# A change to a kernel

A Trainium2 kernel in Tile. Each change is traced through the code before it is run; then its result is given, and at the end why.

## The inputs

The reference program's inputs, by name, type and shape:

~~~text
L0_attn_x: float32 [16, 512, 128]
L0_attn_qkv_w: float32 [384, 128]
L0_attn_qkv_b: float32 [384]
L0_attn_proj_w: float32 [128, 128]
L0_attn_proj_b: float32 [128]
L0_ffn_router_w: float32 [160, 128]
L0_ffn_expert_bias: float32 [160]
L0_ffn_w_gate: float32 [160, 64, 128]
L0_ffn_w_down: float32 [160, 128, 64]
L0_ffn_w_gate_shared: float32 [64, 128]
L0_ffn_w_down_shared: float32 [128, 64]
L0_c: float32 [16, 128]
L0_wmod: float32 [128, 768]
~~~

## The kernel

This version passes the check below.

~~~python
from contextlib import ExitStack
from collections import deque
from types import SimpleNamespace
import concourse.bass as bass
import concourse.tile as tile
from concourse import mybir
from concourse._compat import with_exitstack
FP = mybir.dt.float32
BF = mybir.dt.bfloat16
I32 = mybir.dt.int32
AF = mybir.ActivationFunctionType
ALU = mybir.AluOpType
AX = mybir.AxisListType
PSUM = bass.MemoryType.PSUM
SA, CA, GA, SB, CB, GB = range(6)
NB = 16
S = 512
D = 128
P = 128
NBLK = S // P
H = 16
HD = 8
HP = 32
GH = P // HP
NG = H // GH
NREP = 4
MROW = 96
VW = 168
E = 160
I = 64
NC = E * I // P
GROUPS = (4, 4, 4, 3, 1)
TOPK = 8
FAR = 1e30
LAG = 3
PACE, PACE_SLOTS = 1.3, 0.75
AFTER, LATER, AHEAD, SLACK = 0.8, 3.0, 3.0, 3.0
URGENT = 3
EPS = 1e-5
TOPK_EPS = 1e-9
ROUTED = 2.5
SCALE = HD ** -0.5
def slot_blocks(batches):
    return TOPK * NBLK * batches + NC
NKM = slot_blocks(max(GROUPS))
def spare(batches):
    return 8 if batches > 1 else 6
def heads_of(v):
    return v[:, :, 0 : H * (HD + 1)].rearrange("p n (h e) -> p n h e", e=HD + 1)
@with_exitstack
def block_kernel(ctx: ExitStack, tc: tile.TileContext, t: dict, out: bass.AP):
    nc = tc.nc
    PE, SP = mybir.EngineType.PE, mybir.EngineType.SP
    ctx.enter_context(
        tc.manual_schedule(engines={PE, SP, mybir.EngineType.Activation, mybir.EngineType.DVE})
    )
    const = ctx.enter_context(tc.tile_pool(name="const", bufs=1))
    sb = ctx.enter_context(tc.tile_pool(name="sb", bufs=1))
    now = SimpleNamespace(ps=None, pairs=3)
    steps = Steps()
    vec, act = Counted(nc.vector, steps, "vec"), Counted(nc.scalar, steps, "act")
    def load(name, shape, dt=FP, rows=False, pool=const):
        dst = pool.tile(shape, dt, tag=name, name=name)
        nc.sync.dma_start(out=dst, in_=t[name].partition_broadcast(P) if rows else t[name])
        return dst
    def mm(out_, lhsT, rhs, start=True, stop=True, share=1):
        steps.last = nc.tensor.matmul(out_, lhsT=lhsT, rhs=rhs, start=start, stop=stop).ins
        n = 1
        for d in rhs.shape[1:]:
            n *= d
        steps.work(max(n, 64) * (4 if rhs.dtype == FP else 1) / share / 2400)
    def turned(out_, in_, ident):
        steps.last = nc.tensor.transpose(out_, in_, ident).ins
        steps.work(0.11 if in_.dtype == FP else 0.06)
    xs = {}
    def fetch_x(b):
        xs[b] = sb.tile([P, NBLK, D], FP, tag="x", name="x", bufs=5)
        nc.sync.dma_start(out=xs[b], in_=t["x"][b].rearrange("(n p) d -> p n d", p=P))
    fetch_x(0)
    with tc.tile_pool(name="pmod", bufs=1, space=PSUM) as pp, tc.tile_pool(
        name="smod", bufs=1
    ) as sp:
        mod = modulation(nc, t, const, pp, sp)
        wproj = load("wprojT", [D, D])
        bv, bproj = load("bv", [D, 1], pool=sp), load("bproj", [D, 1], pool=sp)
        bias_e = load("bias_e", [1, E], pool=sp)
        gated = const.tile([D, NB], FP, tag="gated", name="gated")
        pb_ = pp.tile([D, 1], FP)
        mm(pb_, wproj, bv)
        nc.vector.tensor_tensor(bproj, pb_, bproj, ALU.add)
        nc.vector.tensor_scalar(gated, mod[:, GA, :], bproj, None, ALU.mult)
        bias3 = const.tile([3, E], BF, tag="bias3", name="bias3")
        three_ = sp.tile([1, 3, E], BF)
        nc.vector.tensor_copy(three_[:, 0, :], bias_e)
        nc.vector.tensor_tensor(bias_e, bias_e, three_[:, 0, :], ALU.subtract)
        nc.vector.tensor_copy(three_[:, 1, :], bias_e)
        nc.vector.tensor_tensor(three_[:, 2, :], bias_e, three_[:, 1, :], ALU.subtract)
        for i in range(3):
            nc.sync.dma_start(out=bias3[i : i + 1, :], in_=three_[:, i, :])
    attn = ExitStack()
    sa = attn.enter_context(tc.tile_pool(name="attn", bufs=1))
    now.ps = attn.enter_context(tc.tile_pool(name="attn_ps", bufs=1, space=PSUM))
    c = SimpleNamespace(
        ident=load("ident", [P, P]),
        wqk=load("wqk", [D, 2, 2, D], pool=sa),
        bqk=load("bqk", [D, 2, 2], pool=sa),
        turn=load("turn", [D, 2, S], pool=sa),
        wv=load("wvT", [D, D], pool=sa),
        identb=load("identb", [P, P], BF),
        mask_q=load("mask_q", [P, 2, P], BF, pool=sa),
        mask_k=load("mask_k", [P, 2, P], BF, pool=sa),
        wproj=wproj,
        onesb=load("onesb", [P, P], BF),
    )
    def load_rest():
        c.wrout = load("wroutT", [D, E])
        c.wgs = load("wgsT", [D, I])
        c.wds = load("wdsT", [I, D])
        c.ones = load("ones", [P, 1])
        c.earlier = load("earlier", [P, P], BF)
        c.high = load("high", [P, E])
        c.half = load("half", [2, P], BF)
        c.many = load("many", [1, P], BF)
        c.pairs = load("pairs", [NC, 2, NC])
        c.spread = load("spread", [NC, 2, E])
        c.table = load("table", [P, 2, NKM])
    eps = const.tile([P, 1], FP, tag="eps", name="eps")
    nc.vector.memset(eps, EPS)
    minus = const.tile([P, 1], FP, tag="minus", name="minus")
    nc.vector.memset(minus, -1.0)
    zeros = const.tile([P, 2, D], FP, tag="zeros", name="zeros")
    nc.vector.memset(zeros, 0.0)
    def bank2():
        return now.ps.tile([P, 2, S], FP, tag="s", name="s", bufs=now.pairs)
    def bank(shape=None, dt=FP):
        return now.ps.tile(shape or [P, S], dt, tag="o", name="o", bufs=1)
    stat = const.tile([P, 2, NB * NBLK, 2], FP, tag="stat", name="stat")
    def moments(kind, b, blocks):
        for j in blocks:
            six = sb.tile([P, 6], FP, tag="six", name="six", bufs=2)
            vec.bn_stats(six, xs[b][:, j, :])
            vec.bn_aggr(stat[:, kind, b * NBLK + j, :], six)
    def invert(kind, b):
        s = stat[:, kind, b * NBLK : (b + 1) * NBLK, 1]
        act.activation(s, s, AF.Ln, bias=eps)
        act.activation(s, s, AF.Exp, scale=-0.5)
    def offsets(kind, b):
        m = stat[:, kind, b * NBLK : (b + 1) * NBLK, 0]
        s = stat[:, kind, b * NBLK : (b + 1) * NBLK, 1]
        vec.scalar_tensor_tensor(m, m, -1.0, s, ALU.mult, ALU.mult)
    def normalize(y, kind, b):
        for j in range(NBLK):
            n = b * NBLK + j
            act.activation(
                y[:, j, :],
                xs[b][:, j, :],
                AF.Identity,
                bias=stat[:, kind, n, 0:1],
                scale=stat[:, kind, n, 1:2],
            )
    NO_SYNC = mybir.DependencyInfo(mybir.DependencyClass.NoSync, mybir.DependencyReason.DATA)
    SYNC = mybir.DependencyInfo(mybir.DependencyClass.Sync, mybir.DependencyReason.DATA)
    behind = []
    def in_order(ins):
        if behind:
            tc.add_manual_dep(ins, behind[-1].name, NO_SYNC, reason="order of issue")
        behind.append(ins)
    def paced(ins):
        if steps.last is not None:
            tc.add_manual_dep(ins, steps.last.name, SYNC, reason="pace")
        in_order(ins)
    def side(op, *args):
        in_order(getattr(nc.gpsimd, op)(*args).ins)
        return LATER
    reps = []
    for i in range(NREP):
        pair = [
            sa.tile([P, GH, S], BF, tag=f"{side_}rep{i}", name=f"{side_}rep{i}") for side_ in "qk"
        ]
        for rep in pair:
            (in_order(nc.gpsimd.memset(rep, 0.0).ins) if i else nc.vector.memset(rep, 0.0))
        ones_ = pair[1][MROW : MROW + 3]
        (in_order(nc.gpsimd.memset(ones_, 1.0).ins) if i else nc.vector.memset(ones_, 1.0))
        reps.append(pair)
    vs = [sa.tile([P, NBLK, VW], FP, tag=f"v{i}", name=f"v{i}") for i in range(3)]
    for v in vs:
        in_order(nc.gpsimd.memset(v, 0.0).ins)
        in_order(nc.gpsimd.memset(heads_of(v)[:, :, :, HD : HD + 1], 1.0).ins)
    parts = [tc.dram_tile([2, NG, 3 * HD, GH * S], BF, name=f"parts{i}") for i in range(3)]
    done = {}
    def prepare(b):
        for j in range(0, NBLK, 2):
            moments(0, b, (j, j + 1))
            yield
        invert(0, b)
        yield
        offsets(0, b)
        yield
        xn = sa.tile([P, NBLK, D], FP, tag="xn", name="xn")
        normalize(xn, 0, b)
        yield
        pt = bank2()[:, 0, :]
        for j in range(NBLK):
            turned(pt[:, j * P : (j + 1) * P], xn[:, j, :], c.ident)
        hT = sa.tile([D, S], FP, tag="hT", name="hT")
        act.activation(
            hT, pt, AF.Identity, bias=mod[:, SA, b : b + 1], scale=mod[:, CA, b : b + 1]
        )
        for work in (rotate(b, 0, hT), rotate(b, 1, hT), values(b, hT)):
            steps.add(3, work, AFTER)
        yield
    def rotate(b, side_, hT):
        pq = bank2()
        rot = sa.tile([P, 2, S], FP, tag="rot", name="rot", bufs=2)
        for n in range(2):
            mm(pq[:, n, :], c.wqk[:, n, side_, :], hT)
        for n in range(2):
            vec.scalar_tensor_tensor(
                rot[:, n, :],
                pq[:, n, :],
                c.bqk[:, n, side_ : side_ + 1],
                c.turn[:, n, :],
                ALU.add,
                ALU.mult,
            )
        yield
        r = rot[:, 0, :]
        vec.tensor_tensor(r, r, rot[:, 1, :], ALU.add)
        three = sa.tile([P, 3, S], BF, tag="three", name="three", bufs=2)
        act.copy(three[:, 0, :], r)
        yield
        yield side("tensor_tensor", r, r, three[:, 0, :], ALU.subtract)
        act.copy(three[:, 1, :], r)
        yield
        yield side("tensor_tensor", three[:, 2, :], r, three[:, 1, :], ALU.subtract)
        to = parts[b % 3]
        for i in range(3):
            if side_ == 0:
                out_ = to[0].rearrange("g (d i) t -> (g d) i t", i=3)[:, i, :]
            else:
                out_ = to[1][:, HD * i : HD * (i + 1), :]
            nc.sync.dma_start(out=out_, in_=three[:, i, :])
        done[b] = done.get(b, 0) + 1
    def values(b, hT):
        pv = bank2()[:, 0, :].rearrange("p (j d) -> p j d", d=D)
        for j in range(NBLK):
            mm(pv[:, j, :], hT[:, j * P : (j + 1) * P], c.wv)
        act.copy(
            heads_of(vs[b % 3])[:, :, :, 0:HD], pv.rearrange("p j (h d) -> p j h d", d=HD)
        )
        done[b] = done.get(b, 0) + 1
        yield
    def fetch(gg):
        b, g = divmod(gg, NG)
        q, k = (rep[0 : 9 * HD].rearrange("r h t -> r (h t)") for rep in reps[gg % NREP])
        of = parts[b % 3]
        nc.sync.dma_start(out=k, in_=of[1, g].unsqueeze(1).broadcast_to([3 * HD, 3, GH * S]))
        for j in range(3):
            nc.sync.dma_start(out=q[3 * HD * j : 3 * HD * (j + 1)], in_=of[0, g])
    def scores(gg, heads, spans, keys):
        q, k = reps[gg % NREP]
        s = bank2().rearrange("p a t -> p (a t)").rearrange("p (h t) -> p h t", h=len(heads))
        n_bank = len(heads) // 2
        for a, h in enumerate(heads):
            for m, (i, c0) in enumerate(spans):
                first = m == 0 and a % n_bank == 0
                blk = slice(i * P, (i + 1) * P)
                if keys:
                    mm(s[:, a, c0 : c0 + S - P * i], k[:, h, blk], q[:, h, i * P : S], first, False)
                else:
                    n = P * (i + 1)
                    mm(
                        s[:, a, c0 : c0 + n], q[0:MROW, h, blk], k[0:MROW, h, 0:n], first, False
                    )
        mask = c.mask_k if keys else c.mask_q
        for a in range(2):
            if len(heads) == 4:
                c0 = 0 if keys else P
                mm(s[:, 2 * a : 2 * a + 2, c0 : c0 + P], c.identb, mask, False, True)
            elif len(spans) == 2:
                c0 = 0 if keys else 2 * P
                to = s[:, a, c0 : c0 + 2 * P].rearrange("p (n t) -> p n t", n=2)
                mm(to, c.identb, mask, False, True)
            else:
                c0 = 0 if keys else S - P
                mm(s[:, a, c0 : c0 + P], c.identb, mask[:, 0, :], False, True)
        return s
    mins = {}
    def maxima(gg, heads, spans):
        if gg not in mins:
            mins[gg] = sa.tile([P, NBLK, GH], FP, tag="mins", name="mins", bufs=3)
        s = scores(gg, heads, spans, False)
        for i, c0 in spans:
            vec.tensor_reduce(
                mins[gg][:, i, heads.start : heads.stop],
                s[:, :, c0 : c0 + P * (i + 1)],
                AX.X,
                ALU.max,
                negate=True,
            )
    MAXIMA = (
        (range(0, 2), ((3, 0),)),
        (range(2, 4), ((3, 0),)),
        (range(0, 2), ((2, 0), (0, 3 * P))),
        (range(2, 4), ((2, 0), (0, 3 * P))),
        (range(0, 4), ((1, 0),)),
    )
    def shift(gg):
        m = mins.pop(gg)
        ms = sa.tile([P, NBLK, 3, GH], BF, tag="ms", name="ms", bufs=2)
        vec.tensor_copy(ms[:, :, 0, :], m)
        vec.tensor_tensor(m, m, ms[:, :, 0, :], ALU.subtract)
        vec.tensor_copy(ms[:, :, 1, :], m)
        vec.tensor_tensor(ms[:, :, 2, :], m, ms[:, :, 1, :], ALU.subtract)
        yield "o"
        pm = bank([3 * GH, S], BF)
        for j in range(NBLK):
            turned(pm[:, j * P : (j + 1) * P], ms[:, j].rearrange("p i h -> p (i h)"), c.identb)
        mT = sa.tile([3 * GH, S], BF, tag="mT", name="mT", bufs=2)
        act.copy(mT, pm)
        nc.sync.dma_start(out=reps[gg % NREP][0][MROW : MROW + 3], in_=mT)
        shifted.add(gg)
    shifted = set()
    WEIGHTS = {0: (0, 0), 3: (1, 0), 1: (1, P), 2: (2, 0)}
    EXPS = (
        (range(0, 2), ((0, 0),)),
        (range(2, 4), ((0, 0),)),
        (range(0, 2), ((3, 0), (1, P))),
        (range(2, 4), ((3, 0), (1, P))),
        (range(0, 4), ((2, 0),)),
    )
    pts = [
        sa.tile([P, GH, n], FP, tag=f"pT{i}", name=f"pT{i}") for i, n in enumerate((S, S, 2 * P))
    ]
    def exponentials(gg, heads, spans):
        s = scores(gg, heads, spans, True)
        pT = pts[WEIGHTS[spans[0][0]][0]]
        act.activation(pT[:, heads.start : heads.stop, :], s, AF.Exp, scale=SCALE)
    def weighted(gg, i, av):
        b, g = divmod(gg, NG)
        which, c0 = WEIGHTS[i]
        for r in range(GH):
            at = (GH * g + r) * (HD + 1)
            mm(
                av[HP * r : HP * (r + 1), i * P : S],
                vs[b % 3][:, i, at : at + HP],
                pts[which][:, r, c0 : c0 + S - P * i],
                i == 0,
                i == 2,
                share=GH,
            )
    def collect(g, avs, att):
        pt = bank()
        for j in range(NBLK):
            turned(pt[:, j * P : (j + 1) * P], avs[:, j * P : (j + 1) * P], c.ident)
        wide_ = pt.rearrange("p (j h d) -> p j h d", j=NBLK, d=HP)
        rs = sb.tile([P, NBLK, GH], FP, tag="rs", name="rs")
        vec.reciprocal(rs, wide_[:, :, :, HD])
        n = HD * GH
        vec.tensor_tensor(
            att[:, :, g * n : (g + 1) * n].rearrange("p j (h d) -> p j h d", d=HD),
            wide_[:, :, :, 0:HD],
            rs.unsqueeze(3).broadcast_to([P, NBLK, GH, HD]),
            ALU.mult,
        )
    def project(b, att):
        pt = bank2()[:, 0, :]
        for j in range(NBLK):
            turned(pt[:, j * P : (j + 1) * P], att[:, j, :], c.ident)
        aT = sb.tile([D, S], FP, tag="gT", name="aT")
        act.copy(aT, pt)
        yield
        py = bank2()[:, 0, :]
        mm(py, c.wproj, aT)
        yT = sb.tile([D, S], FP, tag="gT", name="yT")
        act.activation(
            yT, py, AF.Identity, bias=gated[:, b : b + 1], scale=mod[:, GA, b : b + 1]
        )
        yield
        pt = bank2()[:, 0, :]
        for j in range(NBLK):
            turned(pt[:, j * P : (j + 1) * P], yT[:, j * P : (j + 1) * P], c.ident)
        vec.tensor_tensor(xs[b], xs[b], pt.rearrange("p (j d) -> p j d", d=D), ALU.add)
        nc.sync.dma_start(out=rest[b], in_=xs[b])
    rest = [tc.dram_tile([P, NBLK, D], FP, name=f"rest{b}") for b in range(NB)]
    rows = [tc.dram_tile([P, NBLK, D], FP, name=f"rows{b}") for b in range(NB)]
    keys = [tc.dram_tile([P, NBLK, E], FP, name=f"keys{b}") for b in range(NB)]
    chosen = [tc.dram_tile([P, NBLK, E], BF, name=f"chosen{b}") for b in range(NB)]
    somes = const.tile([1, len(GROUPS)], I32, tag="somes", name="somes")
    class Group:
        def __init__(self, g):
            self.g, self.size, self.first = g, GROUPS[g], sum(GROUPS[:g])
            self.tb = NBLK * self.size
            self.nk = slot_blocks(self.size)
            self.nq = self.nk // 4
            self.idx = sb.tile([P, self.tb, TOPK], I32, tag=f"idx{g}", name="idx")
            self.pid = sb.tile([1, self.nq, 9], I32, tag=f"pid{g}", name="pid")
            self.some = somes[:, g : g + 1]
            self.m, self.before = [], []
            self.hide = tc.dram_tile([2, self.nk * P], BF, name=f"hide{g}")
            self.xg = tc.dram_tile([self.nk * P, D], FP, name=f"xg{g}")
            self.yg = tc.dram_tile([self.nk * P, D], FP, name=f"yg{g}")
        def clear(self, k):
            to = self.xg
            if k < 0:
                to, k = self.yg[4 * P * (self.nq - spare(self.size)) :, :], -4 - k
            view = to.rearrange("(p n) d -> p n d", p=P)[:, k : k + 4, :]
            nc.sync.dma_start(
                out=view.rearrange("p (a n) d -> p a n d", a=2),
                in_=zeros.unsqueeze(1).broadcast_to([P, 2, 2, D]),
            )
    def route(gr, i):
        b = gr.first + i
        for j in range(0, NBLK, 2):
            moments(1, b, (j, j + 1))
            yield
        invert(1, b)
        pr = bank2()[:, 0, 0 : 2 * D].rearrange("p (n d) -> p n d", d=D)
        for n, kind in enumerate((SB, CB)):
            mm(pr[:, n, :], mod[:, kind, b : b + 1].broadcast_to([D, P]), c.ident)
        row = sb.tile([P, 2, D], FP, tag="row", name="row")
        act.copy(row, pr)
        yield
        offsets(1, b)
        yield
        h = sb.tile([P, NBLK, D], FP, tag="h", name="h")
        normalize(h, 1, b)
        xs.pop(b)
        yield
        full = [P, NBLK, D]
        side("tensor_tensor", h, h, row[:, 1:2, :].broadcast_to(full), ALU.mult)
        yield side("tensor_tensor", h, h, row[:, 0:1, :].broadcast_to(full), ALU.add) + 1.5
        nc.sync.dma_start(out=rows[b], in_=h)
        pt = bank2()[:, 0, :]
        for j in range(NBLK):
            turned(pt[:, j * P : (j + 1) * P], h[:, j, :], c.ident)
        hT = sb.tile([D, S], FP, tag="hT2", name="hT2")
        act.copy(hT, pt)
        yield
        pl = bank2()[:, :, 0 : 2 * E]
        for j in range(NBLK):
            to = pl[:, j // 2, j % 2 * E : (j % 2 + 1) * E]
            mm(to, hT[:, j * P : (j + 1) * P], c.wrout, j % 2 == 0, False)
            mm(to, c.onesb[0:3, :], bias3, False, j % 2 == 1)
        key = sb.tile([P, NBLK, E], FP, tag="prob", name="prob")
        act.activation(
            key.rearrange("p (a j) e -> p a (j e)", a=2), pl, AF.Exp, scale=-1.0
        )
        act.activation(key, key, AF.Identity, bias=minus, scale=-1.0)
        yield
        nc.sync.dma_start(out=keys[b], in_=key)
        top = sb.tile([P, NBLK, TOPK], FP, tag="top", name="top")
        marked = sb.tile([P, NBLK, E], FP, tag="marked", name="marked")
        for j in range(NBLK):
            vec.max(top[:, j, :], key[:, j, :])
            vec.match_replace(
                out=marked[:, j, :],
                in_to_replace=top[:, j, :],
                in_values=key[:, j, :],
                imm_value=1.0,
            )
            if j % 2:
                yield
        m = sb.tile([P, NBLK, E], BF, tag="m", name="m", bufs=max(GROUPS) + 2)
        vec.tensor_scalar(m, marked, 0.0, None, ALU.is_gt)
        nc.sync.dma_start(out=chosen[b], in_=m)
        gr.m.append(m)
        yield
        before = sb.tile([P, E], BF, tag="before", name="before", bufs=max(GROUPS) + 3)
        if i == 0:
            vec.memset(before, 0.0)
            gr.before.append(before)
            before = sb.tile([P, E], BF, tag="before", name="before", bufs=max(GROUPS) + 3)
        two = sb.tile([P, 2, E], BF, tag="two", name="two")
        vec.tensor_tensor(two, m[:, 0:2, :], m[:, 2:4, :], ALU.add)
        vec.tensor_tensor(two[:, 0, :], two[:, 0, :], two[:, 1, :], ALU.add)
        vec.tensor_tensor(before, gr.before[-1], two[:, 0, :], ALU.add)
        gr.before.append(before)
    def place(gr):
        tmp = lambda shape, dt, tag: sb.tile(shape, dt, tag=tag, name=tag)
        nk = gr.nk
        pc = bank2()[:NC, 0, 0:2]
        for a in range(2):
            mm(
                pc[:, a : a + 1],
                gr.before[-1].rearrange("p (k a) -> p a k", a=2)[:, a, :],
                c.onesb[:, 0:1],
            )
        num = tmp([NC, 6], FP, "num")
        whole = tmp([NC, 1], I32, "whole")
        vec.tensor_copy(num[:, 0:1], pc[:, 0:1])
        vec.tensor_tensor(num[:, 1:2], num[:, 0:1], pc[:, 1:2], ALU.add)
        vec.tensor_scalar(whole, num[:, 1:2], float(P - 1), None, ALU.add)
        vec.tensor_scalar(whole, whole, 7, None, ALU.arith_shift_right)
        vec.tensor_scalar(num[:, 2:3], whole, 1.0, None, ALU.max)
        blocks, slots = c.table[:, 0, :nk], c.table[:, 1, :nk]
        yield
        pe = bank2()[:NC, 0, 0:2]
        for a in range(2):
            mm(pe[:, a : a + 1], c.pairs[:, a, :], num[:, 2:3])
        edge = tmp([NC, 2], FP, "edge")
        vec.tensor_copy(edge, pe)
        vec.tensor_scalar(num[:, 3:4], edge[:, 0:1], float(P), None, ALU.mult)
        vec.tensor_tensor(num[:, 4:5], num[:, 0:1], num[:, 3:4], ALU.add)
        vec.tensor_tensor(num[:, 5:6], num[:, 1:2], num[:, 3:4], ALU.add)
        yield
        pb = bank2()[0:1, 0, 0:E]
        for n, col in enumerate((3, 0)):
            mm(pb, num[:, col : col + 1], c.spread[:, n, :], n == 0, n == 1)
        first = tmp([1, 2, E], I32, "first")
        digits = tmp([1, 2, E], BF, "digits")
        vec.tensor_scalar(first[:, 0, :], pb, 1.0, None, ALU.add)
        vec.tensor_scalar(first[:, 1, :], first[:, 0, :], 255, None, ALU.bitwise_and)
        vec.tensor_scalar(first[:, 0, :], first[:, 0, :], 8, None, ALU.logical_shift_right)
        vec.tensor_copy(digits, first)
        yield
        pair = tmp([NC, 2, NKM], FP, "of")
        ended, of = pair[:, 0, :nk], pair[:, 1, :nk]
        vec.tensor_scalar(ended, blocks[:NC, :], edge[:, 1:2], None, ALU.is_ge)
        vec.tensor_scalar(of, blocks[:NC, :], edge[:, 0:1], None, ALU.is_ge)
        vec.tensor_tensor(of, of, ended, ALU.subtract)
        yield
        pp_ = bank2()[0:1, 0, 0:nk]
        mm(pp_, c.ones[:NC, :], ended)
        pid = gr.pid[:, : gr.nq, :]
        four = pp_.rearrange("o (q j) -> o q j", j=4)
        n0 = nk - 4 * spare(gr.size)
        vec.tensor_scalar(gr.some, pp_[:, n0 : n0 + 1], float(NC), None, ALU.is_lt)
        vec.tensor_scalar(pid[:, :, 1:5], four, float(NC - 1), None, ALU.min)
        vec.tensor_scalar(pid[:, :, 0:1], four[:, :, 0:1], float(NC - 4), None, ALU.min)
        vec.tensor_tensor(
            pid[:, :, 5:9],
            pid[:, :, 1:5],
            pid[:, :, 0:1].broadcast_to([1, gr.nq, 4]),
            ALU.subtract,
        )
        yield
        for i in range(gr.size):
            m = gr.m[i]
            eight = tmp([P, NBLK, TOPK], FP, "eight")
            key = tmp([P, NBLK, E], FP, "key")
            pk = bank2()[:, :, 0 : 2 * E]
            for j in range(NBLK):
                terms = [(c.onesb, gr.before[i]), (c.earlier, m[:, j, :])]
                terms += [(c.onesb, m[:, e, :]) for e in range(j)]
                terms += [(c.many, digits[:, 0, :]), (c.onesb[0:1, :], digits[:, 1, :])]
                for n, (w, r) in enumerate(terms):
                    to = pk[:, j // 2, j % 2 * E : (j % 2 + 1) * E]
                    mm(to, w, r, j % 2 == 0 and n == 0, j % 2 == 1 and n == len(terms) - 1)
            vec.tensor_tensor(
                key.rearrange("p (a j) e -> p a (j e)", a=2),
                pk,
                m.rearrange("p (a j) e -> p a (j e)", a=2),
                ALU.mult,
            )
            yield
            for j in range(NBLK):
                vec.max(eight[:, j, :], key[:, j, :])
            yield
            at = gr.idx[:, NBLK * i : NBLK * (i + 1), :]
            low = tmp([P, 2, NBLK, TOPK], I32, "low")
            vec.tensor_scalar(at, eight, 1.0, None, ALU.subtract)
            vec.tensor_scalar(low[:, 0], at, P - 1, 2, ALU.bitwise_and, ALU.logical_shift_left)
            vec.tensor_scalar(low[:, 1], at, 7, 3, ALU.logical_shift_right, ALU.bitwise_and)
            vec.tensor_scalar(at, at, -4 * P, None, ALU.bitwise_and)
            vec.tensor_tensor(at, at, low[:, 0], ALU.add)
            vec.tensor_tensor(at, at, low[:, 1], ALU.add)
            scatters.append((gr, i))
            yield
        yield "o"
        lim = tmp([P, NKM, 2], FP, "lim")[:, :nk, :]
        for a in range(2):
            pl = bank([P, nk])
            mm(pl, num[:, 4 + a : 5 + a].broadcast_to([NC, P]), of)
            vec.tensor_tensor(lim[:, :, a], pl, slots, ALU.is_gt)
            yield "o"
        vec.tensor_tensor(lim[:, :, 1], lim[:, :, 1], lim[:, :, 0], ALU.subtract)
        flat = tmp([P, 2 * NKM], BF, "flat")[:, : 2 * nk]
        vec.tensor_scalar(
            flat, lim.rearrange("p n a -> p (n a)"), 1.0, FAR, ALU.subtract, ALU.mult
        )
        yield "o"
        pa = bank([P, -(-2 * NKM // P) * P], BF)
        for n, c0 in enumerate(range(0, 2 * nk, P)):
            k = min(P, 2 * nk - c0)
            turned(pa[:k, n * P : (n + 1) * P], flat[:, c0 : c0 + k], c.identb)
            hide = sb.tile([P, P], BF, tag="hide", name="hide", bufs=2)
            vec.tensor_copy(hide[:k], pa[:k, n * P : (n + 1) * P])
            for a in range(2):
                nc.sync.dma_start(
                    out=gr.hide[a, c0 * I : (c0 + k) * I].rearrange("(n s) -> n s", s=P),
                    in_=hide[a:k:2],
                )
        yield
    scatters = deque()
    next_rows = deque()
    def look_ahead():
        if scatters:
            gr, i = scatters.popleft()
            h = sb.tile([P, NBLK, D], FP, tag="hs", name="hs", bufs=2)
            nc.sync.dma_start(out=h, in_=rows[gr.first + i])
            next_rows.append((gr, i, h))
    def scattering():
        while True:
            while not next_rows:
                look_ahead()
                yield None
            gr, i, h = next_rows.popleft()
            look_ahead()
            for j in range(NBLK):
                for k in range(TOPK):
                    s = nc.gpsimd.indirect_dma_start(
                        out=gr.xg,
                        out_offset=bass.IndirectOffsetOnAxis(
                            ap=gr.idx[:, NBLK * i + j, k : k + 1], axis=0
                        ),
                        in_=h[:, j, :],
                        in_offset=None,
                    ).ins
                    tc.declare_no_dep(s, group=f"scatter{gr.g}", reason="every slot once")
                    tc.add_to_no_dep_group(f"scatter{gr.g}", s)
                    paced(s)
                    left[gr.g] -= 1
                    yield s
    left = [GROUPS[g] * NBLK * TOPK for g in range(len(GROUPS))]
    moe = SimpleNamespace(sb=None)
    class Quad:
        def __init__(self, gr, q):
            self.gr, self.q = gr, q
            self.rows = slice(4 * q * P, 4 * (q + 1) * P)
            self.alone = False
        def numbers(self, engine, at, n, top):
            return nc.values_load_multi_w_load_instructions(
                self.gr.pid[0:1, self.q, at : at + n],
                engines=[engine],
                min_val=0,
                max_val=top,
                skip_runtime_bounds_check_because="it counts pairs, and is clipped",
            )[1]
        ALONE = {"xs": "a", "xT": "b", "su": "a", "wd": "c", "wq": "d", "y": "b"}
        def tile(self, shape, tag, bufs):
            if self.alone:
                return moe.sb.tile(shape, FP, tag=self.ALONE.get(tag, "alone_" + tag), name=tag)
            return moe.sb.tile(shape, FP, tag=tag, name=tag, bufs=bufs)
        def load(self):
            self.xs = self.tile([P, 4, D], "xs", 4)
            nc.sync.dma_start(
                out=self.xs, in_=self.gr.xg[self.rows, :].rearrange("(p n) d -> p n d", n=4)
            )
        def load_hide(self):
            if self.q % 2 == 0:
                two = moe.sb.tile([2, 2, S], BF, tag="hides", name="hides", bufs=3)
                at = slice(4 * P * self.q, 4 * P * (self.q + 2))
                nc.sync.dma_start(
                    out=two, in_=self.gr.hide[:, at].rearrange("a (n s) -> a n s", s=S)
                )
                self.hide, self.other.hide = two[:, 0, :], two[:, 1, :]
        def load_down(self):
            (p0,) = self.numbers(SP, 0, 1, NC - 4)
            self.wd = self.tile([P, 4, D], "wd", 4)
            nc.sync.dma_start(out=self.wd, in_=t["wdT"][:, bass.ds(p0, 4), :])
        def turn(self):
            pt = now.ps.tile([P, S], FP, tag="turn", name="turn", bufs=2)
            for j in range(4):
                turned(pt[:, j * P : (j + 1) * P], self.xs[:, j, :], c.ident)
            self.xT = self.tile([P, S], "xT", 3)
            act.copy(self.xT, pt)
        def fetch_up(self):
            self.wq = self.tile([P, 4, P], "wq", 3)
            for j, pid in enumerate(self.numbers(mybir.EngineType.DVE, 1, 4, NC - 1)):
                vec.tensor_copy(
                    self.wq[:, j, :], wg[:, bass.ds(pid, 1), :].rearrange("p o n -> p (o n)")
                )
        def up(self):
            pu = now.ps.tile([P, S], FP, tag="up", name="up", bufs=2)
            for j in range(4):
                to = pu[:, j * P : (j + 1) * P]
                mm(
                    to,
                    self.wq[:, j, :],
                    self.xT[:, j * P : (j + 1) * P],
                    j == 0,
                    False,
                )
            mm(pu, c.half, self.hide, False, True)
            self.u = self.tile([P, S], "su", 3)
            act.activation(self.u, pu, AF.Silu)
        def name_down(self):
            self.at = self.numbers(PE, 5, 4, 3)
        def down(self):
            py = now.ps.tile([P, S], FP, tag="down", name="down")
            for j in range(4):
                mm(
                    py[:, j * D : (j + 1) * D],
                    self.u[:, j * P : (j + 1) * P],
                    self.wd[:, bass.ds(self.at[j], 1), :].rearrange("p o n -> p (o n)"),
                )
            y = self.tile([P, 4, D], "y", 2)
            act.copy(y.rearrange("p n d -> p (n d)"), py)
            nc.sync.dma_start(
                out=self.gr.yg[self.rows, :].rearrange("(p n) d -> p n d", n=4), in_=y
            )
    def spare_quads(gr):
        some = nc.values_load_multi_w_load_instructions(
            gr.some, min_val=0, max_val=1,
            skip_runtime_bounds_check_because="it is the result of a comparison",
        )[1][0]
        with tc.If(some != 0):
            for q in range(gr.nq - spare(gr.size), gr.nq):
                quad = Quad(gr, q)
                quad.alone = True
                quad.hide = moe.sb.tile([2, S], BF, tag="alone_hide", name="hide")
                nc.sync.dma_start(out=quad.hide, in_=gr.hide[:, 4 * P * q : 4 * P * (q + 1)])
                for stage in ("load", "load_down", "fetch_up", "turn", "up", "name_down", "down"):
                    getattr(quad, stage)()
    residual = {}
    def shared_expert(b):
        xr = moe.sb.tile([P, NBLK, D], FP, tag="xr", name="xr", bufs=3)
        nc.sync.dma_start(out=xr, in_=rest[b])
        h = moe.sb.tile([P, NBLK, D], FP, tag="hr", name="hr")
        nc.sync.dma_start(out=h, in_=rows[b])
        yield "o"
        pg = bank([P, D])
        mm(pg, mod[:, GB, b : b + 1].broadcast_to([D, P]), c.ident)
        gate = moe.sb.tile([P, D], FP, tag="gate", name="gate", bufs=4)
        act.copy(gate, pg)
        yield "o"
        pt = bank()
        for j in range(NBLK):
            turned(pt[:, j * P : (j + 1) * P], h[:, j, :], c.ident)
        hT = moe.sb.tile([D, S], FP, tag="hrT", name="hrT")
        act.copy(hT, pt)
        wdg = moe.sb.tile([I, D], FP, tag="wdg", name="wdg")
        vec.tensor_tensor(wdg, c.wds, gate[0:I, :], ALU.mult)
        yield "o"
        ph = bank()[:I, :]
        mm(ph, c.wgs, hT)
        us = moe.sb.tile([I, S], FP, tag="us", name="us")
        act.activation(us, ph, AF.Silu)
        yield "o"
        py = bank([P, NBLK, D])
        for j in range(NBLK):
            mm(py[:, j, :], us[:, j * P : (j + 1) * P], wdg)
        vec.tensor_tensor(xr, xr, py, ALU.add)
        residual[b] = [xr, gate, None]
        steps.add(1, weights(b), AFTER)
    def weights(b):
        key = moe.sb.tile([P, NBLK, E], FP, tag="wkey", name="wkey")
        nc.sync.dma_start(out=key, in_=keys[b])
        m = moe.sb.tile([P, NBLK, E], BF, tag="wm", name="wm")
        nc.sync.dma_start(out=m, in_=chosen[b])
        yield LATER
        base = moe.sb.tile([P, NBLK, E], FP, tag="base", name="base")
        vec.tensor_tensor(base, m, c.high.unsqueeze(1).broadcast_to([P, NBLK, E]), ALU.mult)
        eight = moe.sb.tile([P, 2, NBLK, TOPK], FP, tag="weight8", name="weight8")
        yield
        bits = key.bitcast(I32)
        digit = moe.sb.tile([P, NBLK, E], I32, tag="digit", name="digit")
        both = digit.bitcast(FP)
        for n, (by, mask) in enumerate(((16, 0x7FFF), (0, 0xFFFF))):
            vec.tensor_scalar(digit, bits, by, mask, ALU.logical_shift_right, ALU.bitwise_and)
            vec.tensor_tensor(both, base, digit, ALU.add)
            yield
            for j in range(NBLK):
                vec.max(eight[:, n, j, :], both[:, j, :])
                if j % 2:
                    yield
        two = moe.sb.tile([P, 2, NBLK, TOPK], I32, tag="two8", name="two8")
        vec.tensor_copy(two, eight)
        vec.tensor_scalar(two, two, 0xFFFF, None, ALU.bitwise_and)
        vec.tensor_scalar(two[:, 0], two[:, 0], 16, None, ALU.logical_shift_left)
        vec.tensor_tensor(two[:, 0], two[:, 0], two[:, 1], ALU.bitwise_or)
        w = moe.sb.tile([P, NBLK, TOPK], FP, tag="w", name="w", bufs=3)
        vec.reciprocal(w, two[:, 0].bitcast(FP))
        rs = moe.sb.tile([P, NBLK], FP, tag="sum8", name="sum8")
        vec.tensor_reduce(rs, w, AX.X, ALU.add)
        vec.tensor_scalar(rs, rs, TOPK_EPS, None, ALU.add)
        vec.reciprocal(rs, rs)
        vec.tensor_scalar(rs, rs, ROUTED, None, ALU.mult)
        vec.tensor_tensor(w, w, rs.unsqueeze(2).broadcast_to([P, NBLK, TOPK]), ALU.mult)
        residual[b][2] = w
    gathers, sums = deque(), deque()
    def gathering():
        while True:
            while not gathers:
                yield None
            gr, i, j = gathers.popleft()
            got = moe.sb.tile([P, TOPK, D], FP, tag="got", name="got", bufs=LAG + 2)
            for k in range(TOPK):
                s = nc.gpsimd.indirect_dma_start(
                    out=got[:, k, :],
                    out_offset=None,
                    in_=gr.yg,
                    in_offset=bass.IndirectOffsetOnAxis(
                        ap=gr.idx[:, NBLK * i + j, k : k + 1], axis=0
                    ),
                ).ins
                paced(s)
                yield s
            sums.append((gr, i, j, got))
    def combine(gr, i, j, got):
        b = gr.first + i
        xr, gate, w = residual[b]
        vec.tensor_tensor(
            got, got, w[:, j, :].unsqueeze(2).broadcast_to([P, TOPK, D]), ALU.mult
        )
        for n in (4, 2, 1):
            vec.tensor_tensor(got[:, 0:n, :], got[:, 0:n, :], got[:, n : 2 * n, :], ALU.add)
        vec.tensor_tensor(got[:, 0, :], got[:, 0, :], gate, ALU.mult)
        vec.tensor_tensor(xr[:, j, :], xr[:, j, :], got[:, 0, :], ALU.add)
        if j == NBLK - 1:
            nc.sync.dma_start(out=out[b].rearrange("(n p) d -> p n d", p=P), in_=xr)
    NGG = NB * NG
    groups = [Group(g) for g in range(len(GROUPS))]
    clears = deque((gr, k) for gr in groups for k in range(0, gr.nk, 4))
    clears.extend((gr, -4 - 4 * k) for gr in groups for k in range(spare(gr.size)))
    wg = const.tile([D, NC, P], FP, tag="wg", name="wg")
    placed, atts, collected = set(), {}, set()
    def stream(*sources):
        return next((s for s in map(next, sources) if s is not None), None)
    scatter = scattering()
    class Pacer:
        def __init__(self, pace, *sources):
            self.pace, self.sources, self.due = pace, sources, steps.now
        def __call__(self):
            while steps.now >= self.due:
                self.due = max(self.due, steps.now - 4 * self.pace) + self.pace
                if stream(*self.sources) is None:
                    break
    def collecting(gg, avs):
        b, g = divmod(gg, NG)
        if g == 0:
            atts[b] = sb.tile([P, NBLK, D], FP, tag="att", name="att")
        collect(g, avs, atts[b])
        collected.add(gg)
        if g == NG - 1:
            steps.add(2, projecting(b), AFTER)
        yield
    def projecting(b):
        yield from project(b, atts.pop(b))
        (gr,) = (gr for gr in groups if gr.first <= b < gr.first + gr.size)
        steps.add(3, routing(gr, b - gr.first), AFTER)
    def routing(gr, i):
        yield from route(gr, i)
        if i == gr.size - 1:
            steps.add(2, placing(gr), AFTER)
    def placing(gr):
        while gr.g and gr.g - 1 not in placed:
            yield
        yield from place(gr)
        placed.add(gr.g)
    def need(there):
        while not there():
            if not steps.tick():
                steps.skip()
    class Behind:
        gg = av = None
    behind_ = Behind()
    def late(i):
        gg, av = behind_.gg, behind_.av
        if gg is None:
            return
        weighted(gg, i, av)
        if i == 2:
            need(lambda: gg == 0 or gg - 1 in collected)
            avs = sb.tile([P, S], FP, tag="avs", name="avs")
            act.copy(avs, av)
            steps.add(1, collecting(gg, avs), steps.behind() + AFTER, "o")
    def attend(gg, pacer):
        def e(n):
            return lambda: exponentials(gg, *EXPS[n])
        def m(n):
            return lambda: gg + 2 < NGG and maxima(gg + 2, *MAXIMA[n])
        def shift_next():
            if gg + 2 < NGG:
                steps.add(0, shift(gg + 2), steps.behind())
        def w(i):
            return lambda: late(i)
        def first():
            behind_.gg, behind_.av = gg, now.ps.tile([P, S], FP, tag="av", name="av")
            weighted(gg, 0, behind_.av)
        order = (m(0), e(0), m(1), e(1), w(1), m(2), w(3), e(2), m(3), w(2), m(4), e(3), e(4), first)
        need(lambda: gg in shifted)
        for n, item in enumerate(order):
            item()
            if n == 10:
                shift_next()
            if n % 3 == 1 and clears:
                gr, k = clears.popleft()
                gr.clear(k)
            steps.tick()
            pacer()
        if gg + NREP < NGG:
            need(lambda: done.get((gg + NREP) // NG) == 3)
            fetch(gg + NREP)
    nc.scalar.preload_act_table_set("natural_log_exp_and_others")
    fetch_x(1)
    fetch_x(2)
    load_rest()
    steps.add(3, prepare(0))
    need(lambda: done.get(0) == 3)
    fetch(0)
    fetch(1)
    steps.add(3, prepare(1))
    for gg in range(2):
        for heads, spans in MAXIMA:
            maxima(gg, heads, spans)
            steps.tick()
        steps.add(0, shift(gg), steps.behind())
        if gg == 0:
            fetch(2)
            fetch(3)
    need(lambda: done.get(1) == 3)
    pacer = Pacer(PACE, scatter)
    for gg in range(NGG):
        b, g = divmod(gg, NG)
        if g == 0 and b + 2 < NB:
            steps.add(3, prepare(b + 2))
        if g == 2 and b + 3 < NB:
            need(lambda: b < 2 or b - 2 not in xs)
            fetch_x(b + 3)
        attend(gg, pacer)
        k = (gg - 41) // 2
        if gg % 2 and 0 <= k < 8:
            sl = slice(k * NC // 8, (k + 1) * NC // 8)
            nc.sync.dma_start(out=wg[:, sl, :], in_=t["wgT"][:, sl, :])
    for i in (1, 3, 2):
        late(i)
        steps.tick()
    for gr, k in clears:
        gr.clear(k)
    attn.close()
    moe.sb = ctx.enter_context(tc.tile_pool(name="moe", bufs=1))
    now.ps = ctx.enter_context(tc.tile_pool(name="moe_ps", bufs=1, space=PSUM))
    now.pairs = 1
    gather = gathering()
    pacer = Pacer(PACE_SLOTS, scatter, gather)
    quads = [Quad(gr, q) for gr in groups for q in range(gr.nq - spare(gr.size))]
    for even, odd in zip(quads[::2], quads[1::2]):
        even.other, odd.other = odd, even
    shares = deque((gr.first + i) for gr in groups for i in range(gr.size))
    shared_last, gathered_last = None, -1
    def prepare_sums():
        nonlocal shared_last, gathered_last
        if gathers:
            gathered_last = gathers[0][0].first + gathers[0][1]
        if shares and shares[0] <= gathered_last + 1 and (
            shared_last is None or shared_last in residual
        ):
            shared_last = shares.popleft()
            steps.add(1, shared_expert(shared_last))
    def add_up(most):
        while len(sums) > most:
            b = sums[0][0].first + sums[0][1]
            while b not in residual or residual[b][2] is None:
                prepare_sums()
                if not steps.tick():
                    steps.skip()
            combine(*sums.popleft())
    for i in range(-3, len(quads) + 5):
        for stage, q in (
            ("load", i + 3),
            ("load_hide", i),
            ("load_down", i - 1),
            ("fetch_up", i),
            ("turn", i),
            ("up", i - 2),
            ("name_down", i - 3),
            ("down", i - 4),
        ):
            if not 0 <= q < len(quads):
                continue
            quad = quads[q]
            if stage == "load" and quad.q == 0:
                need(lambda: quad.gr.g in placed)
                while left[quad.gr.g]:
                    stream(scatter)
            getattr(quad, stage)()
            if stage == "down" and quad.q == quad.gr.nq - spare(quad.gr.size) - 1:
                spare_quads(quad.gr)
                gathers.extend((quad.gr, k, j) for k in range(quad.gr.size) for j in range(NBLK))
        prepare_sums()
        steps.tick()
        pacer()
        add_up(LAG)
    while stream(gather) is not None:
        steps.tick()
        add_up(2)
        prepare_sums()
    add_up(0)
class Counted:
    def __init__(self, engine, steps, name):
        self.engine, self.steps, self.name = engine, steps, name
        self.rate, self.fixed = (960, 0.15) if name == "vec" else (1200, 0.22)
    def __getattr__(self, op):
        def call(*args, **kwargs):
            n = 1
            for a in (*args, *kwargs.values()):
                k = 1
                for d in getattr(a, "shape", ())[1:]:
                    k *= d
                n = max(n, k)
            us = n / self.rate * (6 if op == "reciprocal" else 1) + self.fixed
            self.steps.follow(self.name, us)
            return getattr(self.engine, op)(*args, **kwargs)
        return call
class Steps:
    def __init__(self):
        self.now = self.free = 0.0
        self.ends = {"vec": 0.0, "act": 0.0}
        self.all, self.last = [], None
    def work(self, us):
        self.now = max(self.now + us, *(e - AHEAD for e in self.ends.values()))
    def follow(self, name, us):
        self.ends[name] = max(self.ends[name], self.now + 0.3) + us
    def behind(self):
        return max(0.0, max(self.ends.values()) - self.now)
    def add(self, rank, steps, delay=0.0, kind=None):
        self.all.append([rank, self.now + delay, kind, steps])
        self.all.sort(key=lambda s: s[0])
    def tick(self, most=2):
        ran = 0
        for s in list(self.all):
            if ran == most:
                break
            if s[1] > self.now or (s[2] == "o" and self.free > self.now):
                continue
            if s[0] > URGENT and self.behind() > SLACK and self.now - s[1] < 1:
                continue
            what = next(s[3], self)
            after = self.now + self.behind()
            if s[2] == "o":
                self.free = after + 0.3
            if what is self:
                self.all.remove(s)
            else:
                s[1] = after + (what if isinstance(what, float) else AFTER)
                s[2] = what if what == "o" else None
            ran += 1
        return ran
    def skip(self):
        self.now = max(
            self.now + 0.1, min(max(s[1], self.free if s[2] else 0.0) for s in self.all)
        )
def modulation(nc, t, const, pp, sp):
    cT = sp.tile([D, NB], FP, name="cT")
    wmod = sp.tile([D, 6 * D], FP, name="wmod")
    nc.sync.dma_start(out=cT, in_=t["cT"])
    nc.sync.dma_start(out=wmod, in_=t["wmod"])
    mod = const.tile([D, 6, NB], FP, tag="mod", name="mod")
    sc = sp.tile([D, NB], FP)
    nc.scalar.activation(sc, cT, AF.Silu)
    pm = pp.tile([D, 6, NB], FP)
    for k in range(6):
        nc.tensor.matmul(
            pm[:, k, :], lhsT=wmod[:, k * D : (k + 1) * D], rhs=sc, start=True, stop=True
        )
    nc.vector.tensor_copy(mod, pm)
    for k in (CA, CB):
        nc.vector.tensor_scalar(mod[:, k, :], mod[:, k, :], 1.0, None, ALU.add)
    for k in (GA, GB):
        g = mod[:, k, :]
        sign = sp.tile([D, NB], FP)
        nc.vector.tensor_scalar(sign, g, 0.0, 2.0, ALU.is_ge, ALU.mult)
        nc.vector.tensor_scalar(sign, sign, 1.0, None, ALU.subtract)
        mag = sp.tile([D, NB], FP)
        nc.vector.tensor_scalar(mag, g, -1.0, None, ALU.mult)
        nc.vector.tensor_tensor(mag, mag, g, ALU.max)
        nc.vector.tensor_scalar(mag, mag, 0.25, None, ALU.max)
        nc.vector.tensor_tensor(g, sign, mag, ALU.mult)
    return mod
_OUT = (NB, S, D)
def _dims():
    import numpy as np
    return np.tile(np.repeat(np.arange(HD), GH), NG)
def _constants():
    import ml_dtypes
    import numpy as np
    bf = ml_dtypes.bfloat16
    half = HD // 2
    freqs = np.float32(1.0) / np.float32(10000.0) ** (
        np.arange(half, dtype=np.float32) / np.float32(half)
    )
    angles = np.arange(S, dtype=np.float32)[:, None] * freqs[None, :].astype(np.float32)
    cos, sin = np.cos(angles).T, np.sin(angles).T
    turn = np.stack(
        [
            np.concatenate([cos, cos])[_dims()],
            np.concatenate([-sin, sin])[_dims()],
        ],
        1,
    )
    above = np.triu(np.ones((P, P), np.float32), k=1) * np.float32(-1e30)
    pair, expert = np.arange(NC), np.arange(E)
    slot, block = np.arange(P), np.arange(NKM)
    return {
        "turn": turn.astype(np.float32),
        "ident": np.eye(P, dtype=np.float32),
        "onesb": np.ones((P, P), bf),
        "ones": np.ones((P, 1), np.float32),
        "earlier": np.triu(np.ones((P, P)), k=1).astype(bf),
        "pairs": np.stack(
            [pair[:, None] < pair[None, :], pair[:, None] <= pair[None, :]], 1
        ).astype(np.float32),
        "spread": np.stack(
            [pair[:, None] == expert // 2, (pair[:, None] == expert // 2) & (expert % 2 == 1)], 1
        ).astype(np.float32),
        "table": np.stack(
            [np.tile(block, (P, 1)), slot[:, None] + P * block[None, :]], 1
        ).astype(np.float32),
        "identb": np.eye(P, dtype=np.float32).astype(bf),
        "mask_q": np.stack([above, above], 1).astype(bf),
        "mask_k": np.stack([above.T, above.T], 1).astype(bf),
        "many": np.full((1, P), 256, bf),
        "high": np.tile((expert + 1) * 65536.0, (P, 1)).astype(np.float32),
        "half": np.repeat(np.eye(2), I, 1).astype(bf),
    }
def kernel(**inputs):
    import numpy as np
    import concourse.bacc as bacc
    from concourse.bass_utils import run_bass_kernel_spmd
    a = {k.removeprefix("L0_"): np.asarray(v) for k, v in inputs.items()}
    order = np.arange(D).reshape(NG, GH, HD).transpose(0, 2, 1).reshape(D)
    both = np.stack([order, order ^ (HD // 2)])
    wqk = a["attn_qkv_w"][: 2 * D].reshape(2, D, D)[:, both]
    bqk = a["attn_qkv_b"][: 2 * D].reshape(2, D)[:, both]
    arrays = {
        "x": a["attn_x"],
        "cT": a["c"].T,
        "wmod": a["wmod"],
        "wqk": wqk.transpose(3, 1, 0, 2),
        "bqk": bqk.transpose(2, 1, 0),
        "wvT": a["attn_qkv_w"][2 * D :].T,
        "bv": a["attn_qkv_b"][2 * D :].reshape(D, 1),
        "wprojT": a["attn_proj_w"].T,
        "bproj": a["attn_proj_b"].reshape(D, 1),
        "wroutT": a["ffn_router_w"].T,
        "bias_e": a["ffn_expert_bias"].reshape(1, E),
        "wgsT": a["ffn_w_gate_shared"].T,
        "wdsT": a["ffn_w_down_shared"].T,
        "wgT": a["ffn_w_gate"].transpose(2, 0, 1).reshape(D, NC, P),
        "wdT": a["ffn_w_down"].transpose(0, 2, 1).reshape(NC, P, D).transpose(1, 0, 2),
    }
    arrays |= _constants()
    nc = bacc.Bacc("TRN2", target_bir_lowering=False, num_devices=1)
    given, aps = {}, {}
    for name, v in arrays.items():
        v = np.ascontiguousarray(v)
        given[f"in_{name}"] = v
        aps[name] = nc.dram_tensor(
            f"in_{name}", v.shape, mybir.dt.from_np(v.dtype), kind="ExternalInput"
        ).ap()
    out = nc.dram_tensor("out", _OUT, FP, kind="ExternalOutput").ap()
    with tile.TileContext(nc) as tc:
        block_kernel(tc, aps, out)
    r = run_bass_kernel_spmd(nc, [given], core_ids=[0])
    return r.results[0]["out"]
~~~

## The check

Each version is built for the chip and then run in the instruction-level simulator with its race detector on. The run must end, and the outputs must be finite and agree with the reference within bounds. A version can fail by a data race, a semaphore race, a deadlock, NaN or inf, wrong values, a read of memory that it has not written, or a refusal by the build. The simulator fills memory that was never written with NaN and refuses most reads of bytes that still belong to an earlier tile. Tile gives a tile its slot at its first write; tiles of one tag take their slots in the order in which the code first writes them, while other ready work may be reordered; a deadlock over slots is found when the kernel is built.

## Change 1, to the kernel above

~~~diff
--- before.py
+++ after.py
@@ -667,10 +667,14 @@
             act.copy(self.xT, pt)
         def fetch_up(self):
             self.wq = self.tile([P, 4, P], "wq", 3)
-            for j, pid in enumerate(self.numbers(mybir.EngineType.DVE, 1, 4, NC - 1)):
-                vec.tensor_copy(
-                    self.wq[:, j, :], wg[:, bass.ds(pid, 1), :].rearrange("p o n -> p (o n)")
-                )
+            for engine, copy, at in (
+                (mybir.EngineType.Activation, act.copy, 0),
+                (mybir.EngineType.DVE, vec.tensor_copy, 2),
+            ):
+                for j, pid in enumerate(self.numbers(engine, 1 + at, 2, NC - 1), at):
+                    copy(
+                        self.wq[:, j, :], wg[:, bass.ds(pid, 1), :].rearrange("p o n -> p (o n)")
+                    )
         def up(self):
             pu = now.ps.tile([P, S], FP, tag="up", name="up", bufs=2)
             for j in range(4):
@@ -714,6 +718,7 @@
                 for stage in ("load", "load_down", "fetch_up", "turn", "up", "name_down", "down"):
                     getattr(quad, stage)()
     residual = {}
+    weighing, weighed = [], []
     def shared_expert(b):
         xr = moe.sb.tile([P, NBLK, D], FP, tag="xr", name="xr", bufs=3)
         nc.sync.dma_start(out=xr, in_=rest[b])
@@ -743,8 +748,11 @@
             mm(py[:, j, :], us[:, j * P : (j + 1) * P], wdg)
         vec.tensor_tensor(xr, xr, py, ALU.add)
         residual[b] = [xr, gate, None]
+        weighing.append(b)
         steps.add(1, weights(b), AFTER)
     def weights(b):
+        while len(weighed) < weighing.index(b):
+            yield
         key = moe.sb.tile([P, NBLK, E], FP, tag="wkey", name="wkey")
         nc.sync.dma_start(out=key, in_=keys[b])
         m = moe.sb.tile([P, NBLK, E], BF, tag="wm", name="wm")
@@ -779,6 +787,7 @@
         vec.tensor_scalar(rs, rs, ROUTED, None, ALU.mult)
         vec.tensor_tensor(w, w, rs.unsqueeze(2).broadcast_to([P, NBLK, TOPK]), ALU.mult)
         residual[b][2] = w
+        weighed.append(b)
     gathers, sums = deque(), deque()
     def gathering():
         while True:
~~~

### Trace

1. Hunks in order.
 - `fetch_up`: four DVE copies into `wq` become two `act.copy` (columns j=0,1) and two `vec.tensor_copy` (j=2,3). Index registers are read from `pid` on ACT and DVE. Tag `wq` (3 slots, or `d` for a lone quad) is unchanged in shape.
 - Two Python lists, `weighing` and `weighed`, are created.
 - `shared_expert` appends `b` to `weighing` before adding `weights(b)`.
 - `weights` yields while `len(weighed) < weighing.index(b)`, and appends `b` to `weighed` at its end.
 - No pool, PSUM tag or manual semaphore is added.

2. Indices in `fetch_up`. The first pass has at=0: `self.numbers(engine, 1 + at, 2, NC - 1)` slices `pid[0:1, q, 1:3]`, and `enumerate(..., 0)` gives j=0,1. The second has at=2: slice `3:5`, j=2,3. The old slice was `1:5` with j=0..3, so j=0..3 still pair with columns 1..4. `place` writes these as `pid[:, :, 1:5]`, clipped to NC-1 = 79, and `wg` has NC = 80 blocks. No index leaves the tensor.

3. Is each operand legal on ACT? `wg` and `wq` are SBUF fp32 tiles, dim 0 covers 128 partitions and the inner run is 128 elements. An ACT copy is one of the engine's operations according to the Trainium skill, and fp32 goes through fp32 arithmetic, so the weights keep their values. Are register loads possible on ACT? `spare_quads` calls the same loader for `gr.some` with no `engines` list, and its `tc.If` branches every engine, while PE, SP and DVE already use loaded numbers as `bass.ds` offsets. The closing point for lifetime is that ACT is in `manual_schedule`, so load and use stay adjacent, with two values per quad.

4. Does an ACT value reach a DVE instruction, or the reverse? The loop calls `numbers(engine, ...)` afresh for each engine and uses the result only in the matching `copy`. Quad 0: ACT loads columns 1,2 and copies; DVE loads 3,4 and copies. Same on the last quad. Not crossed.

5. Is the data written before ACT reads it? `pid` is written by DVE in `place`. Quad 0 of a group is loaded at trip i=q-3 after `need(lambda: quad.gr.g in placed)`, and its `fetch_up` is three trips later. The `wg` DMAs are issued at odd gg from 41 (k=0) to 55 (k=7), covering 80/8=10 blocks each, before the MoE phase. ACT now needs its own waits on them; Tile derives those from the tile's access history, including the dynamic slice. Both sources therefore have writers traced earlier.

6. Two engines write one tile: is it a race? j covers bytes 512j to 512j+511 of each partition, so ACT holds 0..1023 and DVE 1024..2047. They are disjoint. The four matmuls in `up` read one column block each, with RAW edges to whichever engine wrote it. PE needs waits on both engines, which Tile generates. SBUF has no bank-collision rule like PSUM's, and the ACT and DVE ports are separate.

7. Slots and deadlock. First write of `wq` moves from DVE to ACT. Trip i runs `fetch_up` of i, then `turn` of i, `up` of i-2, `down` of i-4. With 3 slots, quad 3 takes quad 0's slot at trip 3. Quad 0's `up` was traced at trip 2, so its release is earlier in program order. Middle trip 100: slot of quad 97, whose `up` came at trip 99. Does that `up` wait on ACT work queued after the new copies? It needs xT of 97 (ACT, trip 97), the `wq` of 97 and its `hide`, and PSUM `up` slots freed by earlier Silus. All precede. ACT and PE follow trace order, so every wait points backwards.

8. Lone quads in the `If`. Sequence: `load` a, `load_down` c, `fetch_up` d, `turn` b, `up` writes `su` in a after `xs` was transposed, `down` writes y in b after xT was read. For the next quad, `d` is first written by ACT, after PE's `up` of the previous one. Still backwards. The activation function is Copy then Silu; per the Trainium skill, copy is filler in every table set, so no missing function arises.

9. The gate in `weights`. First call: weighing=[0], index 0, `0 < 0` false, it proceeds. For b=1: index 1, it yields until `weighed` has one entry. For b=15: index 15, proceeds when 15 have ended. Shares run 0..15, each once, so `index` is unique. The plain `yield` puts None in `what`, so `s[1]` moves past `now` by at least AFTER, and `tick` walks a snapshot, so no spinning.

10. Can the gate starve or loop forever? `tick(most=2)` lets a waiting generator use one of two runs. The sort on rank is stable and `weights(b)` was added before `weights(b+1)`, so when both are due the earlier one runs first. `add_up` calls `skip` when nothing ran, which advances to the nearest due time; the unfinished `weights(b)` is in `all`, so `min` has entries. Each generator has finite steps, thus `weighed` grows to 16.

11. What if `weights(b)` and `weights(b+1)` interleaved? `base`, `digit`, `weight8` and `wkey` have one slot each, and a new first write on DVE ahead of an older reader on DVE would stall the in-order queue. Moving work between `Counted` clocks shifts `behind()`, so that overlap could be reached; the gate `while len(weighed) < weighing.index(b)` excludes it before `wkey` is allocated.

12. Does postponing `weights` upset `w`, `xr` or `gate`? `shared_expert(b+1)` needs only `shared_last in residual`, unchanged, and `shares[0] <= gathered_last + 1`. With gather at batch b, xr of b+1 takes the slot of b-2. At most about four items wait in `sums` plus one in flight, so b-2 has been combined: with (b,0) in flight the oldest is (b-1,0). `w` has three slots with the same reach and is allocated later than xr. `combine` runs only after `residual[b][2]` is set.

13. Shifted clocks elsewhere. The ACT estimate grows by 2×0.33 µs and DVE falls by about 0.57 µs per quad. Every `bank()` and `bank2()` tile of a side generator is filled and consumed inside one step, so another interleaving cannot split it. Late `route(15)` and `place(3)` allocate different SBUF tags, and `placing` serialises groups. `before` for group 4 reuses slots of group 2, already placed. The riskiest remains are such order-dependent slots, but none was found open.

14. Forecast: no fault is met. The riskiest new access is ACT's first write of `wq`, reusing the slot of quad i-3. It is closed by the stage line `("up", i - 2)`, which traces the old reader a trip earlier. The reordered side work is closed by the gate in `weights`. A pass is expected.

Verdict before the run: it passes the check (chance of passing: 88 in 100).

### Result

The version passed the check. It also gave the right result on a Trainium2 chip.

## Why change 1 passed

A near version deadlocked:

~~~text
DeadlockException: Deadlock detected!
Tile digit_22655 (needed by I-22656, InstTensorScalarPtr from kernel.py::1009) is waiting for a slot of tag 'digit' (without tag= or offset=, a tile's tag is its name) of pool 'moe' (bufs=1); all of that tag's slots are held by digit_22271.
If the tiles on a line above must be live at the same time, raise bufs= for their tag or give some of them another tag.
  line 1158, in kernel: with tile.TileContext(nc) as tc:
~~~

From that version to this one:

~~~diff
--- before.py
+++ after.py
@@ -719,4 +719,5 @@
                     getattr(quad, stage)()
     residual = {}
+    weighing, weighed = [], []
     def shared_expert(b):
         xr = moe.sb.tile([P, NBLK, D], FP, tag="xr", name="xr", bufs=3)
@@ -748,6 +749,9 @@
         vec.tensor_tensor(xr, xr, py, ALU.add)
         residual[b] = [xr, gate, None]
+        weighing.append(b)
         steps.add(1, weights(b), AFTER)
     def weights(b):
+        while len(weighed) < weighing.index(b):
+            yield
         key = moe.sb.tile([P, NBLK, E], FP, tag="wkey", name="wkey")
         nc.sync.dma_start(out=key, in_=keys[b])
@@ -784,4 +788,5 @@
         vec.tensor_tensor(w, w, rs.unsqueeze(2).broadcast_to([P, NBLK, TOPK]), ALU.mult)
         residual[b][2] = w
+        weighed.append(b)
     gathers, sums = deque(), deque()
     def gathering():
~~~

The tight spot is `weights`. Its tiles `base`, `digit`, `weight8` and `wkey` are tagged without `bufs=`, so each has one slot, and the generator yields between the first write of `digit` and its last `vec.max(eight[:, n, j, :], both[:, j, :])`. If `weights` of a later batch writes its own `digit` in such a gap, that write stands on the in-order Vector stream ahead of the earlier batch's remaining reads. The write waits for the slot, and the reads that would free it stand behind the write.

The near version differs only by lacking `weighing`, `weighed` and the gate. Its message names this tag: `digit_22655`, needed by `InstTensorScalarPtr`, waits while `digit_22271` holds the slot. The message does not name the two batches; two live `weights` generators are the likely pair.

`while len(weighed) < weighing.index(b)` keeps a later batch from allocating even `wkey` until the earlier one reaches `weighed.append(b)`. The gate cannot starve: batch 0 has index 0, and each batch waits only on earlier ones.

The starting kernel has the same one-slot tiles and no gate. Only its step order protected it; moving two copies per quad to `act.copy` changed the `Counted` clocks, the likely trigger. The rule comes from the code and the message.

The trace in hindsight. Step 11 decided it: it named `digit` among the one-slot tiles and the gate that precedes `wkey`; the near version's message confirms that hazard. Recounted and right: 0.33 µs per ACT copy and 0.57 µs for two DVE copies (step 13), ten `wg` blocks per DMA from gg 41 to 55 (step 5), quad 3 reusing quad 0's slot (step 7). Step 3's adjacent register loads rest on the builder, and step 13's "already placed" for group 2 rests on step timing, not on a printed gate. The build and simulator pass settle the slot doubts for this schedule; the separate chip run settles the ACT register loads for that run.

To carry over. When work moves between engines in a kernel whose side generators are ordered by estimated engine time, check whether two instances of a generator that yields while holding a one-slot tile can now overlap, and look for a gate before their first allocation.
